# A change to a kernel

A Trainium2 kernel in Tile for eight cores. Each change is traced through the code before it is run; then its result is given, and at the end why.

## The inputs

From the reference program:

~~~python
kernel_name = 'mk_decoder_postln_d1_seqx_r8_6c7853'
~~~

The reference program's inputs, by name, type and shape, before any split over the cores:

~~~text
x: bfloat16 [32, 64, 256]
ctx_512: bfloat16 [32, 64, 64]
L0_attn_Wq: bfloat16 [256, 256]
L0_attn_bq: bfloat16 [256]
L0_attn_Wk: bfloat16 [256, 256]
L0_attn_bk: bfloat16 [256]
L0_attn_Wv: bfloat16 [256, 256]
L0_attn_bv: bfloat16 [256]
L0_attn_Wo: bfloat16 [256, 256]
L0_attn_bo: bfloat16 [256]
L0_attn_alibi_slopes: bfloat16 [16]
L0_ffn_gate_w: bfloat16 [64, 256]
L0_ffn_w_gate_up: bfloat16 [64, 352, 256]
L0_ffn_w_down: bfloat16 [64, 256, 176]
L0_ffn_ws_gate_up: bfloat16 [704, 256]
L0_ffn_ws_down: bfloat16 [256, 352]
~~~

## The kernel

This version passes the check below.

~~~python
import numpy as np
import concourse.bass as bass
from concourse import mybir
from concourse.kernels.custom_comms import mesh
BF = mybir.dt.bfloat16
F16 = mybir.dt.float16
F32 = mybir.dt.float32
ALU = mybir.AluOpType
AF = mybir.ActivationFunctionType
AX = mybir.AxisListType
C = 64
NEG = -30000.0
def input_shard_spec():
    ax = ("core_a", "core_b", "hbm")
    return {
        "x": (ax, None, None),
        "ctx_512": (ax, None, None),
        "L0_ffn_w_gate_up": (ax, None, None),
        "L0_ffn_w_down": (ax, None, None),
    }
def bc(ap, axis, n):
    u = ap.unsqueeze(axis)
    shape = list(u.shape)
    shape[axis] = n
    return u.broadcast_to(shape)
def np_bf16(a):
    import ml_dtypes
    return np.asarray(a, dtype=np.float32).astype(ml_dtypes.bfloat16)
def kernel(tc, ins, outs):
    nc = tc.nc
    G = [list(range(8))]
    V, S, PL, PE = nc.vector, nc.scalar, nc.gpsimd, nc.tensor
    p = np.arange(128)
    ident_np = np.eye(128)
    tri_np = (p[:, None] < p[None, :]).astype(np.float32)
    causal_np = np.where((p[:, None] % 64) >= np.arange(64)[None, :], 0.0, NEG).astype(np.float16)
    kmask_np = (p[:, None] // 8 % 4 == np.arange(4)[None, :]).astype(np.float32)
    words = np.concatenate([
        np_bf16(ident_np).view(np.uint16), np_bf16(tri_np).view(np.uint16),
        causal_np.view(np.uint16), kmask_np.view(np.uint16).reshape(128, 8)], 1)
    import ml_dtypes
    ctab = nc.inline_tensor(np.ascontiguousarray(words).view(ml_dtypes.bfloat16), name="ctab")
    aug = np.zeros((3, 2, 4, 4, 32), np.float32)
    aug[2, 0, :, :, 17] = 1.0
    aug[1, 1, :, :, 16] = 1.0
    pos = np.tile(np.arange(64), 4)
    posr_np = np.stack([np.ones(256), pos, -pos])
    rtab = nc.inline_tensor(np_bf16(np.concatenate([aug.reshape(3, 1024), posr_np], 1)), name="rtab")
    sel_np = (np.arange(64)[:, None, None] % 32 == np.arange(8)[None, :, None]) * np.ones((64, 8, 64))
    stab = nc.inline_tensor(np_bf16(sel_np.reshape(64, 512)), name="stab")
    with tc.sbuf_pool(name="sb", bufs=1) as sb, tc.sbuf_pool(name="wk", bufs=2) as wk, \
            tc.psum_pool(name="ps", bufs=6) as ps, tc.psum_pool(name="pa", bufs=1) as pa:
        def T(shape, dt, name, tag=None):
            return sb.tile(shape, dt, name=name, tag=tag or name)
        def PS(shape, dt, name):
            return ps.tile(shape, dt, name=name, tag="ps")
        def zero(eng, ap):
            eng.memset(ap, 0.0)
        xflat = ins["x"][:].rearrange("b s d -> (b s) d")
        dum = T([128, 8], F32, "dum")
        augt = T([128, 2, 4, 128], BF, "augt")
        posr = T([128, 256], BF, "posr")
        WqP = T([128, 2, 2, 512], BF, "WqP", tag="QT")
        V.memset(augt[:].rearrange("p a g c -> p (a g c)").bitcast(F32), 0.0)
        V.memset(posr[:].bitcast(F32), 0.0)
        V.memset(dum[:], 0.0)
        S.activation(dum[:, 0:1], dum[:, 1:2], AF.Tanh)
        x_tm = T([128, 2, 256], BF, "x_tm")
        nc.scalar.dma_start(out=x_tm[:], in_=xflat.rearrange("(t p) d -> p t d", p=128))
        WT = {n: T([128, 2, 256], BF, n + "T") for n in ("Wq", "Wk", "Wv", "Wo")}
        for n in ("Wq", "Wk", "Wv", "Wo"):
            nc.sync.dma_start_transpose(out=WT[n][:], in_=ins["L0_attn_" + n][:, :])
        ct = T([128, 328], BF, "ct")
        nc.scalar.dma_start(out=ct[:], in_=ctab[:, :])
        ident, tri = ct[:, 0:128], ct[:, 128:256]
        cmt = ct[:, 256:320].bitcast(F16)
        cft = ct[:, 320:328].bitcast(F32)
        nc.scalar.dma_start(out=augt[0:3].rearrange("p a g c -> p (a g c)"), in_=rtab[:, 0:1024])
        nc.scalar.dma_start(out=posr[0:3], in_=rtab[:, 1024:1280])
        bia = T([1, 5, 256], BF, "bia")
        for i, n in enumerate(("bq", "bk", "bv", "bo")):
            PL.dma_start(out=bia[:, i, :], in_=ins["L0_attn_" + n][:].rearrange("(o c) -> o c", o=1))
        PL.dma_start(out=bia[:, 4, 0:16], in_=ins["L0_attn_alibi_slopes"][:].rearrange("(o h) -> o h", o=1))
        ctx_dup = T([128, 4, 64], BF, "ctx_dup")
        cb2 = ins["ctx_512"][:].rearrange("b s d -> s b d")
        PL.dma_start(out=ctx_dup[0:64], in_=cb2)
        PL.dma_start(out=ctx_dup[64:128], in_=cb2)
        sel = T([64, 8, 64], BF, "sel")
        PL.dma_start(out=sel[:], in_=stab[:, :].rearrange("p (h k) -> p h k", h=8))
        gT = T([128, 2, 64], BF, "gT")
        nc.sync.dma_start_transpose(out=gT[:], in_=ins["L0_ffn_gate_w"][:, :])
        wsT = T([128, 2, 704], BF, "wsT")
        nc.sync.dma_start_transpose(out=wsT[:], in_=ins["L0_ffn_ws_gate_up"][:, :])
        wgT = T([128, 2, 2816], BF, "wgT")
        nc.sync.dma_start_transpose(out=wgT[:], in_=ins["L0_ffn_w_gate_up"][:].rearrange("e f h -> (e f) h"))
        wd_flat = ins["L0_ffn_w_down"][:].rearrange("e h f -> (e h f)")
        wd_rows = ins["L0_ffn_w_down"][:].rearrange("e h f -> (e h) f")
        wsd = T([128, 3, 256], BF, "wsd")
        for m, c0 in enumerate((0, 128, 224)):
            nc.sync.dma_start_transpose(out=wsd[:, m:m + 1, :], in_=ins["L0_ffn_ws_down"][:, c0:c0 + 128])
        wd1 = T([128, 1, 2048], BF, "wd1")
        nc.sync.dma_start_transpose(out=wd1[:], in_=wd_rows[:, 0:128])
        wd2e = T([128, 1, 1792], BF, "wd2e")
        nc.sync.dma_start_transpose(
            out=wd2e[:], in_=wd_flat[112:112 + 1792 * 176].rearrange("(r f) -> r f", f=176)[:, 0:128])
        wd2o = T([128, 1, 2048], BF, "wd2o")
        nc.sync.dma_start_transpose(out=wd2o[:], in_=wd_rows[:, 48:176])
        engs = mybir.EngineType
        with tc.manual_schedule(engines={engs.PE, engs.Activation, engs.DVE, engs.Pool}):
            zero(V, WqP[:].rearrange("p w k c -> p (w k c)").bitcast(F32))
            V_bd = T([128, 4, 8, 34], BF, "V_bd")
            zero(PL, V_bd[:].rearrange("p b m c -> p (b m c)").bitcast(F32))
            bvt = T([128, 2, 256], BF, "bvt")
            zero(PL, bvt[:].rearrange("p a c -> p (a c)").bitcast(F32))
            ctx_bd = T([128, 4, 8, 18], BF, "ctx_bd")
            zero(PL, ctx_bd[:].rearrange("p b m c -> p (b m c)").bitcast(F32))
            for tl, c in ((V_bd, 32), (ctx_bd, 16)):
                PL.memset(tl[0:64, :, :, c:c + 1], 1.0)
                PL.memset(tl[64:128, :, :, c + 1:c + 2], 1.0)
            mhalf = T([128, 2], F32, "mhalf")
            PL.memset(mhalf[:], -0.5)
            onesm = T([128, 128], BF, "onesm")
            PL.memset(onesm[:], 1.0)
            lg = T([128, 2, 66], F32, "lg")
            SENT = -3.0e38
            PL.memset(lg[:, :, 64:66], SENT)
            a16 = lambda i: augt[0:1, i].rearrange("p g (i c) -> p i g c", i=4)
            qkT = [T([128, 4, 256], BF, f"qkT{w}") for w in range(2)]
            xT = T([128, 2, 256], BF, "xT")
            xTp = PS([128, 2, 256], BF, "xTp")
            for t in range(2):
                for kt in range(2):
                    PE.transpose(xTp[:, kt, t * 128:(t + 1) * 128], x_tm[:, t, kt * 128:(kt + 1) * 128], ident)
            V.tensor_copy(xT[:], xTp[:])
            for w, n in enumerate(("Wq", "Wk")):
                for kt in range(2):
                    V.tensor_copy(
                        WqP[:, w, kt, :].rearrange("p (g i c) -> p g i c", g=4, i=4)[:, :, :, 0:16],
                        WT[n][:, kt, :].rearrange("p (i g c) -> p g i c", i=4, g=4))
                V.tensor_copy(a16(w)[:, :, :, 0:16], bia[:, w, :].rearrange("p (i g c) -> p i g c", i=4, g=4))
                V.tensor_copy(a16(w)[:, :, :, 16 + w], bia[:, 4, 0:16].rearrange("p (i g) -> p i g", i=4))
            V.tensor_copy(bvt[0:1], bia[:, 2:4, :])
            for w, n in enumerate(("Wq", "Wk")):
                for half in range(2):
                    pq = PS([128, 2, 256], F32, "pq")
                    for gg in range(2):
                        g = half * 2 + gg
                        for kt in range(2):
                            PE.matmul(pq[:, gg, :], lhsT=WqP[:, w, kt, g * 128:(g + 1) * 128], rhs=xT[:, kt, :],
                                      start=(kt == 0), stop=False)
                        PE.matmul(pq[:, gg, :], lhsT=augt[:, w, g, :], rhs=posr[:, :], start=False, stop=True)
                    if half == 0:
                        V.tensor_copy(qkT[w][:, 0:2, :], pq[:])
                    else:
                        S.copy(qkT[w][:, 2:4, :], pq[:])
            qT, kT = qkT
            Sb = [PS([128, 2, 4, 64], F32, f"S{i}") for i in range(4)]
            th = T([128, 2, 16, 64], F16, "th", tag="A0")
            for t in range(2):
                for g in range(4):
                    for bb in range(2):
                        b = 2 * t + bb
                        for i in range(4):
                            PE.matmul(Sb[i][bb * 64:bb * 64 + 64, t, g, :],
                                      lhsT=qT[32 * i:32 * i + 18, g, b * 64:(b + 1) * 64],
                                      rhs=kT[32 * i:32 * i + 18, g, b * 64:(b + 1) * 64],
                                      start=True, stop=True, skip_group_check=True)
                for i in range(4):
                    S.activation(th[:, t, 4 * i:4 * i + 4, :], Sb[i][:, t], AF.Tanh, scale=1.0 / 120.0)
            ctx_rep = T([128, 2, 8, 4, 8], BF, "ctx_rep")
            for t in range(2):
                for bb in range(2):
                    PL.tensor_copy(ctx_rep[bb * 64:bb * 64 + 64, t],
                                   bc(ctx_dup[bb * 64:bb * 64 + 64, 2 * t + bb, :].rearrange("p (g d) -> p g d", g=8), 2, 4))
            PL.tensor_copy(ctx_bd[0:64, :, :, 0:8], ctx_dup[0:64].rearrange("p b (g d) -> p b g d", g=8))
            PL.tensor_copy(ctx_bd[64:128, :, :, 8:16], ctx_dup[64:128].rearrange("p b (g d) -> p b g d", g=8))
            pv = PS([128, 4, 128], F32, "pv")
            for b in range(4):
                for h2 in range(2):
                    for kt in range(2):
                        PE.matmul(pv[h2 * 64:h2 * 64 + 64, b, :], lhsT=xT[:, kt, b * 64:(b + 1) * 64],
                                  rhs=WT["Wv"][:, kt, :].rearrange("p (m h c) -> p m h c", m=8, h=2)[:, :, h2, :],
                                  start=(kt == 0), stop=False, skip_group_check=True)
                    PE.matmul(pv[h2 * 64:h2 * 64 + 64, b, :], lhsT=posr[:, 0:64],
                              rhs=bvt[:, 0, :].rearrange("p (m h c) -> p m h c", m=8, h=2)[:, :, h2, :],
                              start=False, stop=True, skip_group_check=True)
            pvv = pv[:].rearrange("p b (m c) -> p b m c", m=8)
            S.copy(V_bd[0:64, :, :, 0:16], pvv[0:64])
            S.copy(V_bd[64:128, :, :, 16:32], pvv[64:128])
            pc = PS([128, 2, 2, 128], BF, "pc")
            for t in range(2):
                for hh in range(2):
                    PE.transpose(pc[:, t, hh, :], ctx_rep[:, t].rearrange("p g r d -> p (g r d)")[:, hh * 128:(hh + 1) * 128], ident)
            ctxT = T([128, 2, 2, 128], BF, "ctxT")
            S.copy(ctxT[:], pc[:])
            km = T([128, 2, 2, 4, 128], BF, "km")
            def make_km():
                for h in range(4):
                    V.tensor_scalar(km[:, :, :, h].rearrange("p t h c -> p (t h) c"),
                                    ctxT[:].rearrange("p t h c -> p (t h) c"), cft[:, h:h + 1], None, op0=ALU.mult)
            thm = T([128, 2, 16, 64], F16, "thm", tag="A1")
            mf = T([128, 2, 16, 32], F16, "mf")
            mx = T([128, 2, 16], F32, "mx")
            ths = T([128, 2, 16, 64], F16, "ths", tag="A2")
            Pm = T([128, 2, 16, 64], BF, "Pm", tag="A3")
            oTs = T([128, 2, 256], BF, "oTs")
            x1 = T([128, 2, 256], F32, "x1")
            x1b = T([128, 2, 256], BF, "x1b")
            x1T = T([128, 2, 256], BF, "x1T")
            r2 = T([128, 2, 256], F32, "r2")
            x2 = T([128, 2, 256], F32, "x2")
            x2b = T([128, 2, 256], BF, "x2b")
            x2l = T([128, 2, 256], BF, "x2l")
            x2T = T([128, 2, 256], BF, "x2T")
            t8 = T([128, 2, 8], F32, "t8")
            nm = T([128, 2], F32, "nm")
            ex = T([128, 2, 64], F32, "ex")
            Z = T([128, 2], F32, "Z")
            rep = T([128, 2, 66], F32, "rep")
            mask = T([128, 2, 64], BF, "mask")
            PL.memset(t8[:, :, :], SENT)
            iot = T([128, 2, C, 8], BF, "iot")
            PL.iota(iot[:], pattern=[[0, 2], [1, C], [0, 8]], base=1, channel_multiplier=0, allow_small_or_imprecise_dtypes=True)
            def ln_stats(r, nm_, t):
                st = T([128, 6], F32, f"{nm_}st{t}")
                mv = T([128, 2], F32, f"{nm_}mv{t}")
                ve = T([128, 1], F32, f"{nm_}ve{t}")
                rstd = T([128, 1], F32, f"{nm_}rstd{t}")
                V.bn_stats(st[:], r)
                V.bn_aggr(mv[:], st[:])
                V.tensor_scalar(ve[:], mv[:, 1:2], 1e-5, None, op0=ALU.add)
                PL.tensor_tensor(rstd[:], ve[:], mhalf[:, 0:1], op=ALU.pow)
                return mv, rstd
            def ln_apply(r, st, nm_, t, out_bf, out_f32=None):
                mv, rstd = st
                V.tensor_scalar(out_bf, r, mv[:, 0:1], rstd[:], op0=ALU.subtract, op1=ALU.mult)
                if out_f32 is not None:
                    nb = T([128, 1], F32, f"{nm_}nb{t}")
                    V.scalar_tensor_tensor(nb[:], mv[:, 0:1], -1.0, rstd[:], op0=ALU.mult, op1=ALU.mult)
                    S.activation(out_f32, r, AF.Identity, bias=nb[:], scale=rstd[:])
            nmxs = [T([128, 4, 32], BF, f"nmx{t}") for t in range(2)]
            for t in range(2):
                zero(PL, nmxs[t][:].rearrange("p i c -> p (i c)").bitcast(F32))
            def chain(t):
                V.tensor_tensor(thm[:, t], th[:, t], bc(cmt, 1, 16), op=ALU.add)
                V.tensor_tensor(mf[:, t], thm[:, t, :, 0:32], thm[:, t, :, 32:64], op=ALU.max)
                V.tensor_tensor(mf[:, t, :, 0:16], mf[:, t, :, 0:16], mf[:, t, :, 16:32], op=ALU.max)
                V.tensor_reduce(mx[:, t], mf[:, t, :, 0:16], axis=AX.X, op=ALU.max)
                V.tensor_tensor(ths[:, t], thm[:, t], bc(mx[:, t], 2, 64), op=ALU.subtract)
                S.activation(Pm[:, t], ths[:, t], AF.Exp, scale=30.0)
                yield
                pt = PS([128, 8, 128], BF, "pt")
                for m in range(8):
                    PE.transpose(pt[:, m, :], Pm[:, t, 2 * m:2 * m + 2, :].rearrange("p h k -> p (h k)"), ident)
                PT = wk.tile([128, 8, 128], BF, name="PT", tag="PT")
                V.tensor_copy(PT[:], pt[:])
                yield
                po = PS([128, 8, 34], F32, "po")
                for m in range(8):
                    for bb in range(2):
                        PE.matmul(po[bb * 64:bb * 64 + 64, m, :], lhsT=PT[:, m, bb * 64:bb * 64 + 64],
                                  rhs=V_bd[:, 2 * t + bb, m, :], start=True, stop=True, skip_group_check=True)
                rs = wk.tile([128, 8, 2], F32, name="rs", tag="rs")
                V.reciprocal(rs[:], po[:, :, 32:34])
                ob = wk.tile([128, 256], BF, name="ob", tag="ob")
                V.tensor_tensor(ob[:].rearrange("p (m h d) -> p m h d", m=8, h=2),
                                po[:, :, 0:32].rearrange("p m (h d) -> p m h d", h=2), bc(rs[:], 3, 16), op=ALU.mult)
                yield
                wo = PS([128, 256], F32, "wo")
                PE.matmul(wo[:], lhsT=ident, rhs=x_tm[:, t], start=True, stop=False)
                PE.matmul(wo[:], lhsT=posr[:, 0:128], rhs=bvt[:, 1, :], start=False, stop=False)
                pot = PS([128, 2, 128], BF, "pot")
                for kt in range(2):
                    PE.transpose(pot[:, kt, :], ob[:, kt * 128:(kt + 1) * 128], ident)
                V.tensor_copy(oTs[:, :, t * 128:(t + 1) * 128], pot[:])
                yield
                for kt in range(2):
                    PE.matmul(wo[:], lhsT=oTs[:, kt, t * 128:(t + 1) * 128], rhs=WT["Wo"][:, kt, :],
                              start=False, stop=(kt == 1))
                st = ln_stats(wo[:], "l1", t)
                yield
                ln_apply(wo[:], st, "l1", t, x1b[:, t], x1[:, t])
                x1Tp = PS([128, 2, 128], BF, "x1Tp")
                for hh in range(2):
                    PE.transpose(x1Tp[:, hh, :], x1b[:, t, hh * 128:(hh + 1) * 128], ident)
                V.tensor_copy(x1T[:, :, t * 128:(t + 1) * 128], x1Tp[:])
                yield
                nmx = nmxs[t]
                Px = T([128, 32, 64], BF, f"Px{t}", tag=f"Y{t}")
                pss = []
                for i in range(4):
                    if t == 1 and i >= 2:
                        pp = pa.tile([128, 2, 4, 64], F32, name=f"pss{t}{i}", tag=f"acc{i - 2}")
                    else:
                        pp = PS([128, 2, 4, 64], F32, "pss")
                    pss.append(pp)
                for hh in range(2):
                    for bb in range(2):
                        for i in range(4):
                            PE.matmul(pss[i][bb * 64:bb * 64 + 64, hh],
                                      lhsT=x1T[32 * i:32 * i + 32, hh, t * 128 + bb * 64:t * 128 + bb * 64 + 64],
                                      rhs=km[32 * i:32 * i + 32, t, hh, :, bb * 64:bb * 64 + 64],
                                      start=(hh == 0), stop=False, skip_group_check=True)
                PXT = T([128, 16, 128], BF, f"PXT{t}", tag=f"Y{2 + t}")
                flat = [p_[:].rearrange("p h r k -> p (h r) k") for p_ in pss]
                for hf in range(2):
                    for i in (2 * hf, 2 * hf + 1):
                        V.tensor_reduce(nmx[:, i, 0:8], flat[i], axis=AX.X, op=ALU.max, negate=True)
                    pnm = PS([64, 128], BF, "pnm")
                    PE.transpose(pnm[:], nmx[:, 2 * hf:2 * hf + 2, :].rearrange("p i c -> p (i c)"), ident)
                    yield
                    nmT = T([64, 128], BF, f"nmT{t}{hf}")
                    V.tensor_copy(nmT[:], pnm[:])
                    for i2 in range(2):
                        PE.matmul(flat[2 * hf + i2], lhsT=nmT[32 * i2:32 * i2 + 8, :], rhs=sel[32 * i2:32 * i2 + 8],
                                  start=False, stop=True, skip_group_check=True)
                    for i in (2 * hf, 2 * hf + 1):
                        S.activation(Px[:, i * 8:i * 8 + 8], flat[i], AF.Exp, scale=float(1.0 / np.sqrt(8.0)))
                yield
                for hf in range(2):
                    pt = PS([128, 8, 128], BF, "ptx")
                    for m in range(8):
                        PE.transpose(pt[:, m, :], Px[:, 16 * hf + 2 * m:16 * hf + 2 * m + 2, :].rearrange("p h k -> p (h k)"), ident)
                    if hf == 0:
                        V.tensor_copy(PXT[:, 8 * hf:8 * hf + 8], pt[:])
                    else:
                        S.copy(PXT[:, 8 * hf:8 * hf + 8], pt[:])
                    yield
                pox = PS([128, 16, 18], F32, "pox")
                for m in range(16):
                    i, hh, rp = m // 4, m // 2 % 2, m % 2
                    for bb in range(2):
                        PE.matmul(pox[bb * 64:bb * 64 + 64, hh * 8 + i * 2 + rp, :], lhsT=PXT[:, m, bb * 64:bb * 64 + 64],
                                  rhs=ctx_bd[:, 2 * t + bb, hh * 4 + i, :], start=True, stop=True, skip_group_check=True)
                rx = wk.tile([128, 16, 2], F32, name="rx", tag="rx")
                V.reciprocal(rx[:], pox[:, :, 16:18])
                xo = wk.tile([128, 256], F32, name="xo", tag="xo")
                V.tensor_tensor(xo[:].rearrange("p (m h d) -> p m h d", m=16, h=2),
                                pox[:, :, 0:16].rearrange("p m (h d) -> p m h d", h=2), bc(rx[:], 3, 8), op=ALU.mult)
                V.tensor_tensor(r2[:, t], xo[:], x1[:, t], op=ALU.add)
                st = ln_stats(r2[:, t], "l2", t)
                yield
                ln_apply(r2[:, t], st, "l2", t, x2b[:, t], x2[:, t])
                x2Tp = PS([128, 2, 128], BF, "x2Tp")
                for hh in range(2):
                    PE.transpose(x2Tp[:, hh, :], x2b[:, t, hh * 128:(hh + 1) * 128], ident)
                V.tensor_copy(x2T[:, :, t * 128:(t + 1) * 128], x2Tp[:])
                yield
                plg = PS([128, 64], F32, "plg")
                for hh in range(2):
                    PE.matmul(plg[:], lhsT=x2T[:, hh, t * 128:(t + 1) * 128], rhs=gT[:, hh, :], start=(hh == 0), stop=(hh == 1))
                V.tensor_copy(lg[:, t, 0:64], plg[:])
                t8r = T([128, 8], F32, f"t8r{t}")
                V.max(t8r[:], lg[:, t, 0:64])
                V.tensor_copy(t8[:, t, 0:6], t8r[:, 0:6])
                V.match_replace(rep[:, t, :], in_to_replace=t8[:, t, :], in_values=lg[:, t, :], imm_value=3.0e38)
                V.tensor_scalar(mask[:, t], rep[:, t, 0:64], 3.0e38, None, op0=ALU.is_equal)
                V.tensor_scalar(nm[:, t:t + 1], t8r[:, 0:1], -1.0, None, op0=ALU.mult)
                S.activation(ex[:, t, :], lg[:, t, 0:64], AF.Exp, bias=nm[:, t:t + 1], accum_out=Z[:, t:t + 1])
                yield
            pgs = {}
            def shared_up(t):
                for m, c0 in enumerate((0, 128, 224)):
                    if t == 0:
                        pgs[m] = PS([128, 2, 256], F32, "pgs")
                    for gu in range(2):
                        for hh in range(2):
                            PE.matmul(pgs[m][:, gu, t * 128:(t + 1) * 128], lhsT=wsT[:, hh, gu * 352 + c0:gu * 352 + c0 + 128],
                                      rhs=x2T[:, hh, t * 128:(t + 1) * 128], start=(hh == 0), stop=(hh == 1))
            chains = [chain(0), chain(1)]
            def step(t):
                next(chains[t], None)
            NSTEP = 14
            step(0)
            step(1)
            make_km()
            step(0)
            for k in range(2, NSTEP):
                step(0)
                if k == NSTEP - 1:
                    shared_up(0)
                step(1)
                if k == 7:
                    zero(PL, wsd[0:32, 2, :].bitcast(F32))
                    for ap in (wd2e[0:16, 0, :], wd2e[64:128, 0, :], wd2o[0:64, 0, :], wd2o[64:80, 0, :]):
                        zero(PL, ap.bitcast(F32))
            step(1)
            shared_up(1)
            for t in range(2):
                for _ in chains[t]:
                    raise AssertionError("chain not finished")
            S.activation(dum[:, 2:3], ex[:, 1, 0:1], AF.Silu)
            em = T([128, 2, 64], F32, "em")
            SS = T([128, 2], F32, "SS")
            den = T([128, 2], F32, "den")
            wgt = T([128, 2, 4, 2, 8], BF, "wgt")
            rank = T([128, 2, 4, 2, 8], BF, "rank")
            prk = PS([128, 2, 64], F32, "prk")
            PE.matmul(prk[:, 0, :], lhsT=tri, rhs=mask[:, 0, :], start=True, stop=True)
            PE.matmul(prk[:, 1, :], lhsT=tri, rhs=mask[:, 1, :], start=True, stop=False)
            PE.matmul(prk[:, 1, :], lhsT=onesm[:, :], rhs=mask[:, 0, :], start=False, stop=True)
            jes = lambda ap: ap.rearrange("p (s j e) -> p j e s", s=8, j=4)
            for t in range(2):
                V.scalar_tensor_tensor(rank[:, t], jes(prk[:, t]), 1.0, jes(mask[:, t]), op0=ALU.add, op1=ALU.mult)
            P = T([128, 2, 4, 2, C, 8], BF, "P")
            xsend = [T([128, 8, 2, 128], BF, f"xsend{j}", tag=f"XS{j}") for j in range(4)]
            xrecv = [T([128, 8, 2, 128], BF, f"xrecv{j}", tag=f"A{j}") for j in range(4)]
            ysend = [T([128, 8, 256], BF, f"ysend{j}", tag=f"XS{j}") for j in range(4)]
            yrecv = [T([128, 8, 256], BF, f"yrecv{j}", tag=f"Y{j}") for j in range(4)]
            sact = T([128, 3, 256], BF, "sact")
            QT = T([128, 2, 4, 8, 128], BF, "QT")
            acc = {}
            def make_p(j):
                for t in range(2):
                    V.tensor_tensor(P[:, t, j], iot[:], bc(rank[:, t, j], 2, C), op=ALU.is_equal)
            def dispatch(j):
                for hf in range(2):
                    for hh in range(2):
                        pd = PS([128, 4, 2, 64], F32, "pd")
                        for t in range(2):
                            PE.matmul(pd[:], lhsT=x2b[:, t, hh * 128:(hh + 1) * 128],
                                      rhs=P[:, t, j].rearrange("p e c s -> p s e c")[:, hf * 4:hf * 4 + 4],
                                      start=(t == 0), stop=(t == 1))
                        dst = xsend[j][:, hf * 4:hf * 4 + 4, hh, :]
                        src = pd[:].rearrange("p s e c -> p s (e c)")
                        if hh == 0 and hf == 0:
                            V.tensor_copy(dst, src)
                        else:
                            S.copy(dst, src)
                mesh.tile_mesh_alltoall_device(tc, xrecv[j][:].rearrange("p r h c -> p r (h c)"),
                                               xsend[j][:].rearrange("p r h c -> p r (h c)"),
                                               "R p S f -> S p R f", replica_groups=G, stream=f"x{j}")
            def shared_act():
                for m in range(3):
                    ssil = wk.tile([128, 256], BF, name="ssil", tag="ob")
                    S.activation(ssil[:], pgs[m][:, 0, :], AF.Silu)
                    V.tensor_tensor(sact[:, m, :], pgs[m][:, 1, :], ssil[:], op=ALU.mult)
            def shared_down():
                for t in range(2):
                    acc[t] = pa.tile([128, 256], F32, name=f"acc{t}", tag=f"acc{t}")
                    for m in range(3):
                        PE.matmul(acc[t][:], lhsT=sact[:, m, t * 128:(t + 1) * 128], rhs=wsd[:, m, :], start=(m == 0), stop=False,
                                  skip_group_check=True)
                    for r in (x2b, x2l):
                        PE.matmul(acc[t][:], lhsT=ident, rhs=r[:, t], start=False, stop=False, skip_group_check=True)
            Qs = {}
            def make_q(j):
                for t in range(2):
                    Q = wk.tile([128, 128, 8], BF, name="Q", tag="Q")
                    V.tensor_tensor(Q[:].rearrange("p (e c) s -> p e c s", e=2), P[:, t, j], bc(wgt[:, t, j], 2, C), op=ALU.mult)
                    Qs[t] = Q
            def make_qt(j):
                for t in range(2):
                    pq = PS([128, 8, 128], BF, "pqt")
                    for R in range(8):
                        PE.transpose(pq[:, R, :], Qs[t][:, :, R], ident)
                    S.copy(QT[:, t, j], pq[:])
                if j < 3:
                    make_q(j + 1)
            def combine(t, j):
                for R in range(8):
                    PE.matmul(acc[t][:], lhsT=QT[:, t, j, R, :], rhs=yrecv[j][:, R, :], start=False,
                              stop=(j == 3 and R == 7), skip_group_check=True)
            acts = {j: {} for j in range(4)}
            def glu(gu, tag):
                sg = wk.tile([128, 8, C], BF, name="sg", tag="sg")
                a = wk.tile([128, 8, C], BF, name=tag, tag=tag)
                S.activation(sg[:], gu[0][:], AF.Silu)
                V.tensor_tensor(a[:], gu[1][:], sg[:], op=ALU.mult)
                return a
            def up_rem(j):
                gu = []
                for k in range(2):
                    pg = PS([128, 8, C], F32, f"pr{k}")
                    for hh in range(2):
                        for e2 in range(2):
                            c0 = (2 * j + e2) * 352 + k * 176 + 112
                            PE.matmul(pg[e2 * 64:e2 * 64 + 64], lhsT=wgT[:, hh, c0:c0 + 64],
                                      rhs=xrecv[j][:, :, hh, e2 * 64:(e2 + 1) * 64], start=(hh == 0), stop=(hh == 1))
                    gu.append(pg)
                acts[j]["r"] = glu(gu, "a2")
            def up_main(j):
                for e2 in range(2):
                    e = 2 * j + e2
                    gu = []
                    for k in range(2):
                        pg = PS([128, 8, C], F32, f"pg{k}")
                        for hh in range(2):
                            PE.matmul(pg[:], lhsT=wgT[:, hh, e * 352 + k * 176:e * 352 + k * 176 + 128],
                                      rhs=xrecv[j][:, :, hh, e2 * 64:(e2 + 1) * 64], start=(hh == 0), stop=(hh == 1))
                        gu.append(pg)
                    acts[j][e2] = glu(gu, f"a1{e2}")
            def down(j):
                for rp in range(4):
                    py = PS([128, 2, 256], F32, "py")
                    for r2_ in range(2):
                        r = rp * 2 + r2_
                        for e2 in range(2):
                            e = 2 * j + e2
                            PE.matmul(py[e2 * 64:e2 * 64 + 64, r2_, :], lhsT=acts[j][e2][:, r, :], rhs=wd1[:, 0, e * 256:(e + 1) * 256],
                                      start=True, stop=False, skip_group_check=True)
                        for e2 in range(2):
                            e = 2 * j + e2
                            w2 = wd2e if e2 == 0 else wd2o
                            PE.matmul(py[e2 * 64:e2 * 64 + 64, r2_, :], lhsT=acts[j]["r"][:, r, :], rhs=w2[:, 0, e * 256:(e + 1) * 256],
                                      start=False, stop=True, skip_group_check=True)
                    if rp % 2 == 0:
                        V.tensor_copy(ysend[j][:, rp * 2:rp * 2 + 2, :], py[:])
                    else:
                        S.copy(ysend[j][:, rp * 2:rp * 2 + 2, :], py[:])
                mesh.tile_mesh_alltoall_device(tc, yrecv[j][:], ysend[j][:], "R p S f -> S p R f", replica_groups=G, stream=f"y{j}")
            o = outs[0][:].rearrange("b s d -> (b s) d").rearrange("(r t p) d -> t p r d", p=128, t=2)
            of = T([128, 2, 256], BF, "of")
            def finish(t):
                st = ln_stats(acc[t][:], "l3", t)
                ln_apply(acc[t][:], st, "l3", t, of[:, t])
                every = T([128, 8, 256], BF, f"every{t}")
                for p0 in (0, 64):
                    mesh.tile_mesh_allgather_device(tc, every[p0:p0 + 64], of[p0:p0 + 64, t], "R p f -> S p R f",
                                                    replica_groups=G, stream=f"o{t}{p0}")
                    (nc.sync if p0 == 0 else nc.scalar).dma_start(out=o[t][p0:p0 + 64], in_=every[p0:p0 + 64])
            make_p(0)
            for t in range(2):
                PL.tensor_tensor(x2l[:, t], x2[:, t], x2b[:, t], op=ALU.subtract)
            make_p(1)
            dispatch(0)
            make_p(2)
            dispatch(1)
            make_p(3)
            dispatch(2)
            V.tensor_tensor(em[:], ex[:], mask[:], op=ALU.mult)
            V.tensor_reduce(SS[:], em[:], axis=AX.X, op=ALU.add)
            V.scalar_tensor_tensor(den[:], Z[:], 1e-20, SS[:], op0=ALU.mult, op1=ALU.add)
            V.reciprocal(den[:], den[:])
            for t in range(2):
                V.tensor_scalar(wgt[:, t], jes(em[:, t]), den[:, t:t + 1], None, op0=ALU.mult)
            dispatch(3)
            make_q(0)
            shared_act()
            up_rem(0)
            up_main(0)
            shared_down()
            up_rem(1)
            up_main(1)
            make_qt(0)
            down(0)
            up_rem(2)
            up_main(2)
            make_qt(1)
            down(1)
            up_rem(3)
            up_main(3)
            make_qt(2)
            combine(0, 0)
            down(2)
            make_qt(3)
            down(3)
            for t, j in ((1, 0), (0, 1), (0, 2), (1, 1), (0, 3), (1, 2), (1, 3)):
                combine(t, j)
                if j == 3:
                    finish(t)
~~~

## The check

Each version is built for the chip and then run in the instruction-level simulator with its race detector on. The run must end, and the outputs must be finite and agree with the reference within bounds. A version can fail by a data race, a semaphore race, a deadlock, NaN or inf, wrong values, a read of memory that it has not written, or a refusal by the build. The simulator fills memory that was never written with NaN and refuses most reads of bytes that still belong to an earlier tile. Tile gives a tile its slot at its first write; tiles of one tag take their slots in the order in which the code first writes them, while other ready work may be reordered; a deadlock over slots is found when the kernel is built. The race detector takes semaphore waits and drains, with what follows from them, as order. Queue order serves between TensorE's matmuls and transposes, except in the row-tile case below; on another engine it does not order a compute instruction's write after an earlier compute instruction's read, whatever the distance. It also counts as data races, when nothing orders them, two engines on one PSUM bank and 32-partition quadrant, reads included; two matmuls from different row tiles of one tiling mode into one bank and quadrant; and two Pool instructions in which different Q7 cores both read or both write the same 16 partitions, the cores being counted from each operand's start partition. A wait on an engine's compute instruction covers its earlier compute instructions. Most reads of SBUF or PSUM bytes last written under another tensor's name are refused, padding included.

## Change 1, to the kernel above

~~~diff
--- before.py
+++ after.py
@@ -9,6 +9,7 @@
 AF = mybir.ActivationFunctionType
 AX = mybir.AxisListType
 C = 64
+CAP = 64
 NEG = -30000.0
 def input_shard_spec():
     ax = ("core_a", "core_b", "hbm")
@@ -35,17 +36,18 @@
     tri_np = (p[:, None] < p[None, :]).astype(np.float32)
     causal_np = np.where((p[:, None] % 64) >= np.arange(64)[None, :], 0.0, NEG).astype(np.float16)
     kmask_np = (p[:, None] // 8 % 4 == np.arange(4)[None, :]).astype(np.float32)
-    words = np.concatenate([
-        np_bf16(ident_np).view(np.uint16), np_bf16(tri_np).view(np.uint16),
-        causal_np.view(np.uint16), kmask_np.view(np.uint16).reshape(128, 8)], 1)
-    import ml_dtypes
-    ctab = nc.inline_tensor(np.ascontiguousarray(words).view(ml_dtypes.bfloat16), name="ctab")
-    aug = np.zeros((3, 2, 4, 4, 32), np.float32)
+    pos = np.tile(np.arange(64), 4)
+    posr_np = np.zeros((128, 256))
+    posr_np[0], posr_np[1], posr_np[2] = 1.0, pos, -pos
+    aug = np.zeros((128, 2, 4, 4, 32), np.float32)
     aug[2, 0, :, :, 17] = 1.0
     aug[1, 1, :, :, 16] = 1.0
-    pos = np.tile(np.arange(64), 4)
-    posr_np = np.stack([np.ones(256), pos, -pos])
-    rtab = nc.inline_tensor(np_bf16(np.concatenate([aug.reshape(3, 1024), posr_np], 1)), name="rtab")
+    import ml_dtypes
+    words = np.concatenate([
+        np_bf16(ident_np).view(np.uint16), np_bf16(tri_np).view(np.uint16), causal_np.view(np.uint16),
+        np_bf16(posr_np).view(np.uint16), kmask_np.view(np.uint16).reshape(128, 8)], 1)
+    ctab = nc.inline_tensor(np.ascontiguousarray(words).view(ml_dtypes.bfloat16), name="ctab")
+    rtab = nc.inline_tensor(np_bf16(aug.reshape(128, 1024)), name="rtab")
     sel_np = (np.arange(64)[:, None, None] % 32 == np.arange(8)[None, :, None]) * np.ones((64, 8, 64))
     stab = nc.inline_tensor(np_bf16(sel_np.reshape(64, 512)), name="stab")
     with tc.sbuf_pool(name="sb", bufs=1) as sb, tc.sbuf_pool(name="wk", bufs=2) as wk, \
@@ -59,24 +61,21 @@
         xflat = ins["x"][:].rearrange("b s d -> (b s) d")
         dum = T([128, 8], F32, "dum")
         augt = T([128, 2, 4, 128], BF, "augt")
-        posr = T([128, 256], BF, "posr")
         WqP = T([128, 2, 2, 512], BF, "WqP", tag="QT")
-        V.memset(augt[:].rearrange("p a g c -> p (a g c)").bitcast(F32), 0.0)
-        V.memset(posr[:].bitcast(F32), 0.0)
         V.memset(dum[:], 0.0)
-        S.activation(dum[:, 0:1], dum[:, 1:2], AF.Tanh)
         x_tm = T([128, 2, 256], BF, "x_tm")
         nc.scalar.dma_start(out=x_tm[:], in_=xflat.rearrange("(t p) d -> p t d", p=128))
         WT = {n: T([128, 2, 256], BF, n + "T") for n in ("Wq", "Wk", "Wv", "Wo")}
         for n in ("Wq", "Wk", "Wv", "Wo"):
             nc.sync.dma_start_transpose(out=WT[n][:], in_=ins["L0_attn_" + n][:, :])
-        ct = T([128, 328], BF, "ct")
+        ct = T([128, 584], BF, "ct")
         nc.scalar.dma_start(out=ct[:], in_=ctab[:, :])
         ident, tri = ct[:, 0:128], ct[:, 128:256]
         cmt = ct[:, 256:320].bitcast(F16)
-        cft = ct[:, 320:328].bitcast(F32)
-        nc.scalar.dma_start(out=augt[0:3].rearrange("p a g c -> p (a g c)"), in_=rtab[:, 0:1024])
-        nc.scalar.dma_start(out=posr[0:3], in_=rtab[:, 1024:1280])
+        posr = ct[:, 320:576]
+        cft = ct[:, 576:584].bitcast(F32)
+        nc.scalar.dma_start(out=augt[:].rearrange("p a g c -> p (a g c)"), in_=rtab[:, :])
+        S.activation(dum[:, 0:1], dum[:, 1:2], AF.Tanh)
         bia = T([1, 5, 256], BF, "bia")
         for i, n in enumerate(("bq", "bk", "bv", "bo")):
             PL.dma_start(out=bia[:, i, :], in_=ins["L0_attn_" + n][:].rearrange("(o c) -> o c", o=1))
@@ -148,7 +147,7 @@
                         for kt in range(2):
                             PE.matmul(pq[:, gg, :], lhsT=WqP[:, w, kt, g * 128:(g + 1) * 128], rhs=xT[:, kt, :],
                                       start=(kt == 0), stop=False)
-                        PE.matmul(pq[:, gg, :], lhsT=augt[:, w, g, :], rhs=posr[:, :], start=False, stop=True)
+                        PE.matmul(pq[:, gg, :], lhsT=augt[:, w, g, :], rhs=posr, start=False, stop=True)
                     if half == 0:
                         V.tensor_copy(qkT[w][:, 0:2, :], pq[:])
                     else:
@@ -402,6 +401,14 @@
             jes = lambda ap: ap.rearrange("p (s j e) -> p j e s", s=8, j=4)
             for t in range(2):
                 V.scalar_tensor_tensor(rank[:, t], jes(prk[:, t]), 1.0, jes(mask[:, t]), op0=ALU.add, op1=ALU.mult)
+            pcn = PS([128, 64], F32, "pcn")
+            for t in range(2):
+                PE.matmul(pcn[:], lhsT=onesm[:, :], rhs=mask[:, t, :], start=(t == 0), stop=(t == 1))
+            cnt = T([1, 64], BF, "cnt")
+            S.copy(cnt[:], pcn[0:1, :])
+            cnts = T([1, 8, 64], BF, "cnts")
+            mxc = T([1, 1], F32, "mxc")
+            mxi = T([1, 1], mybir.dt.int32, "mxi")
             P = T([128, 2, 4, 2, C, 8], BF, "P")
             xsend = [T([128, 8, 2, 128], BF, f"xsend{j}", tag=f"XS{j}") for j in range(4)]
             xrecv = [T([128, 8, 2, 128], BF, f"xrecv{j}", tag=f"A{j}") for j in range(4)]
@@ -410,9 +417,9 @@
             sact = T([128, 3, 256], BF, "sact")
             QT = T([128, 2, 4, 8, 128], BF, "QT")
             acc = {}
-            def make_p(j):
+            def make_p(j, rk):
                 for t in range(2):
-                    V.tensor_tensor(P[:, t, j], iot[:], bc(rank[:, t, j], 2, C), op=ALU.is_equal)
+                    V.tensor_tensor(P[:, t, j], iot[:], bc(rk[:, t, j], 2, C), op=ALU.is_equal)
             def dispatch(j):
                 for hf in range(2):
                     for hh in range(2):
@@ -455,12 +462,10 @@
                     for R in range(8):
                         PE.transpose(pq[:, R, :], Qs[t][:, :, R], ident)
                     S.copy(QT[:, t, j], pq[:])
-                if j < 3:
-                    make_q(j + 1)
-            def combine(t, j):
+            def combine(t, j, last=False):
                 for R in range(8):
                     PE.matmul(acc[t][:], lhsT=QT[:, t, j, R, :], rhs=yrecv[j][:, R, :], start=False,
-                              stop=(j == 3 and R == 7), skip_group_check=True)
+                              stop=(last and R == 7), skip_group_check=True)
             acts = {j: {} for j in range(4)}
             def glu(gu, tag):
                 sg = wk.tile([128, 8, C], BF, name="sg", tag="sg")
@@ -511,22 +516,22 @@
                 mesh.tile_mesh_alltoall_device(tc, yrecv[j][:], ysend[j][:], "R p S f -> S p R f", replica_groups=G, stream=f"y{j}")
             o = outs[0][:].rearrange("b s d -> (b s) d").rearrange("(r t p) d -> t p r d", p=128, t=2)
             of = T([128, 2, 256], BF, "of")
+            every = [T([128, 8, 256], BF, f"every{t}") for t in range(2)]
             def finish(t):
                 st = ln_stats(acc[t][:], "l3", t)
                 ln_apply(acc[t][:], st, "l3", t, of[:, t])
-                every = T([128, 8, 256], BF, f"every{t}")
-                for p0 in (0, 64):
-                    mesh.tile_mesh_allgather_device(tc, every[p0:p0 + 64], of[p0:p0 + 64, t], "R p f -> S p R f",
+                for p0, n in (((0, 128),) if t == 0 else ((0, 64), (64, 64))):
+                    mesh.tile_mesh_allgather_device(tc, every[t][p0:p0 + n], of[p0:p0 + n, t], "R p f -> S p R f",
                                                     replica_groups=G, stream=f"o{t}{p0}")
-                    (nc.sync if p0 == 0 else nc.scalar).dma_start(out=o[t][p0:p0 + 64], in_=every[p0:p0 + 64])
-            make_p(0)
+                    (nc.sync if p0 == 0 else nc.scalar).dma_start(out=o[t][p0:p0 + n], in_=every[t][p0:p0 + n])
+            make_p(0, rank)
             for t in range(2):
                 PL.tensor_tensor(x2l[:, t], x2[:, t], x2b[:, t], op=ALU.subtract)
-            make_p(1)
+            make_p(1, rank)
             dispatch(0)
-            make_p(2)
+            make_p(2, rank)
             dispatch(1)
-            make_p(3)
+            make_p(3, rank)
             dispatch(2)
             V.tensor_tensor(em[:], ex[:], mask[:], op=ALU.mult)
             V.tensor_reduce(SS[:], em[:], axis=AX.X, op=ALU.add)
@@ -536,6 +541,7 @@
                 V.tensor_scalar(wgt[:, t], jes(em[:, t]), den[:, t:t + 1], None, op0=ALU.mult)
             dispatch(3)
             make_q(0)
+            mesh.tile_mesh_allgather_device(tc, cnts[:], cnt[:], "R p f -> S p R f", replica_groups=G, stream="n")
             shared_act()
             up_rem(0)
             up_main(0)
@@ -543,19 +549,50 @@
             up_rem(1)
             up_main(1)
             make_qt(0)
+            make_q(1)
             down(0)
             up_rem(2)
             up_main(2)
             make_qt(1)
+            make_q(2)
             down(1)
             up_rem(3)
             up_main(3)
             make_qt(2)
+            make_q(3)
+            V.tensor_reduce(mxc[:], cnts[:].rearrange("p r e -> p (r e)"), axis=AX.X, op=ALU.max)
+            V.tensor_copy(mxi[:], mxc[:])
             combine(0, 0)
             down(2)
             make_qt(3)
             down(3)
             for t, j in ((1, 0), (0, 1), (0, 2), (1, 1), (0, 3), (1, 2), (1, 3)):
-                combine(t, j)
+                combine(t, j, j == 3)
                 if j == 3:
                     finish(t)
+            load = nc.values_load(mxi[0:1, 0:1], min_val=0, max_val=256)
+            rank2 = T([128, 2, 4, 2, 8], BF, "rank2")
+            def extra(n):
+                V.tensor_scalar(rank2[:].rearrange("p t j e s -> p (t j e s)"), rank[:].rearrange("p t j e s -> p (t j e s)"),
+                                -float(CAP * n), None, op0=ALU.add)
+                for j in range(4):
+                    xsend[j] = T([128, 8, 2, 128], BF, f"xs{n}{j}", tag=f"XS{j}")
+                    xrecv[j] = T([128, 8, 2, 128], BF, f"xr{n}{j}", tag=f"A{j}")
+                    make_p(j, rank2)
+                    dispatch(j)
+                    make_q(j)
+                    make_qt(j)
+                    up_rem(j)
+                    up_main(j)
+                    ysend[j] = T([128, 8, 256], BF, f"ys{n}{j}", tag=f"XS{j}")
+                    yrecv[j] = T([128, 8, 256], BF, f"yr{n}{j}", tag=f"Y{j}")
+                    down(j)
+                    for t in range(2):
+                        combine(t, j, j == 3)
+                for t in range(2):
+                    finish(t)
+                if (n + 1) * CAP < 256:
+                    with tc.If(load > (n + 1) * CAP):
+                        extra(n + 1)
+            with tc.If(load > CAP):
+                extra(1)
~~~

### Trace

1. Hunks in order.
- `CAP = 64` is added.
- The constant tables are rebuilt: `posr` moves into `ctab`, and `rtab` becomes a full 128 x 1024 table.
- Tile `posr` and the two memsets of `augt` and `posr` go. `ct` grows to 584 columns, `posr` is a slice of it, `augt` is loaded whole, and the Tanh warm-up moves later.
- `rhs=posr` replaces `posr[:, :]`.
- New PSUM tile `pcn` (tag `ps`); new tiles `cnt`, `cnts`, `mxc`, `mxi`.
- `make_p` takes the rank tile, `make_q(j + 1)` leaves `make_qt`, and `combine` takes `last`.
- `every` becomes two tiles made earlier. `finish(0)` gathers 128 partitions at once; `finish(1)` keeps two halves.
- An allgather on stream `n` is added, then a reduction, a cast and a register load.
- `extra(n)` is traced in nested `tc.If` blocks, for n = 1, 2, 3.

2. Constant layout. The words are 128 + 128 + 64 + 256 + 8 = 584, and the tile is `ct = T([128, 584], BF, "ct")`. The order in `words` is ident, tri, causal, posr, kmask, and the slices are 0:128, 128:256, 256:320, 320:576, 576:584. They agree. The fp32 view `cft` starts at byte 1152, a multiple of 4, which the Trainium skill's SBUF page requires for fp32.

3. With the memsets gone, are rows 3 to 127 of `augt` and `posr` written? `posr_np = np.zeros((128, 256))` fills rows 0, 1, 2, and `aug` has 128 rows with entries in rows 1 and 2. The DMA `out=augt[:]...in_=rtab[:, :]` covers 128 x 1024, all of `augt` (2 x 4 x 128 = 1024). Row 0 then takes the biases and slopes through `a16(w)`, written after that DMA in program order on the same tile, so Tile sets a wait. Every byte of both operands is written before the first matmul, and under the right name (`ct` for `posr`).

4. Does `posr` hold the same values for the other uses? `posr[:, 0:64]` and `posr[:, 0:128]` are lhsT with rhs `bvt`, whose rows 1 to 127 are zero from its Pool memset. The row of ones times `bvt[0]` gives the bias. Positions 0 to 63 are exact in bf16. The Tanh reads `dum`, which `V.memset(dum[:], 0.0)` still writes.

5. `pcn` and slots. Tag `ps` has six banks. At this point `pgs` holds three, `prk` one and `pcn` one, and `pd` can take the sixth. `prk` frees after the two `rank` ops and `pcn` after `S.copy(cnt[:], pcn[0:1, :])`, which depends only on the two matmuls. ACT before that copy has only the Silu warm-up on `ex`, which is ready. No cycle is seen. The matmuls sum `mask` over 256 tokens: start on t = 0, stop on t = 1, one group in its own bank. Counts reach at most 256, exact in bf16.

6. The count exchange. `cnt` is [1, 64] and `cnts` is [1, 8, 64], matching "R p f -> S p R f" with S folded as in the output gathers. The stream name `n` is new: none of the x, y or o streams has it. The body of the mesh helper is left out; whether it takes one partition is not shown by a printed line. `cnts` is read later by `V.tensor_reduce(mxc[:], cnts[:]...)`, a Tile-tracked read. Two free axes merge contiguously into 512. Output fp32, max, no low-precision sum. The copy to int32 is of an exact integer.

7. Can that reduction block DVE in a cycle? It stands after `make_q(3)` and before the DVE copies of `down(2)`. It waits for the peers' counts, which each core sends after `dispatch(3)`. A peer's send needs its `cnt`, written before `dispatch(0)`, and its own queue past `dispatch(3)`. No core's send depends on another core's `down(2)`, so the wait ends.

8. Moved `make_q`. Earlier, DVE saw `make_q(1)` at the end of `make_qt(0)`; now it is called directly after `make_qt(0)`, and likewise for 2 and 3. The order is identical. Tag `Q` has two slots, one for each t: `make_q(1)` waits for the transposes of `Qs` of j = 0, already issued on PE. No change.

9. `combine` with `last`. The main round calls `combine(0, 0)` with False, then `combine(t, j, j == 3)`. For t = 0 the order is j = 0, 1, 2, 3; for t = 1 likewise 0, 1, 2, 3. The stop flag lands on the same matmuls as before.

10. `finish(0)` at 128 partitions. `every[0][0:128]` and `of[0:128, 0]` are written whole by `ln_apply`; the output DMA covers `o[0][0:128]`. `finish(1)` covers 0:64 and 64:128. All output rows are written. The Trainium skill's DMA page favours 128 partitions; nothing there opposes this shape.

11. Register load. `values_load(mxi[0:1, 0:1], min_val=0, max_val=256)`: the value is a maximum of counts, within 0 to 256, and gathered, so it is equal on all eight cores. Branches therefore agree, and collectives inside an If cannot be entered by only some cores.

12. Is the If taken? Six experts are picked per token, 256 tokens, 64 experts, a mean of 24. The earlier version dropped ranks above 64 and agreed with the reference, so loads above 64 are unlikely. The block must still build.

13. Extra round, n = 1. `rank2 = rank - 64`: unselected entries become -64, first-round ones lie from -63 to 0, and ranks 65 to 128 map to 1 to 64. `iot` has base 1 and 64 values, so each slot is hit once. n = 2 and 3 reach 256; `(n + 1) * CAP < 256` stops recursion at n = 3. All values are exact in bf16.

14. Tags inside `extra`. `xs` takes tag XS{j} after the last read of the previous `ysend`; `xr` takes A{j} after `up_main(j)`; `yr` takes Y{j} after `combine`. Each earlier tile has finished its accesses by then in traced order, so no slot is held by a later access. `xs` is released by its alltoall before `ys` is written. PSUM demand per step matches the main round, with `pgs` long freed.

15. `acc` keeps accumulating after `finish`: the matmuls have `start=False`. The PSUM page says VectorE accesses leave the bits alone, so they remain set and the sums add. `acc0` and `acc1` are separate banks. The repeated `finish` tiles reuse one-slot tags whose readers have ended.

16. Space grows by `cnts` 1024, `cnt` 128, `rank2` 256 bytes and two tiny tiles, with `posr`'s 512 moved. The pools come to about 185 KiB by rough addition, below the 208 KiB usable; no fault.

17. Weighing. No race, unwritten read or wrong index was found. The riskiest access is the conditional reuse of the A, XS and Y slots by collectives in `tc.If`; it closes on equal `load` across cores and on the finished accesses in step 14. What remains open is the mesh helper's treatment of one partition and of conditional use, which no printed line settles. The forecast is a pass.

Verdict before the run: it passes the check (chance of passing: 66 in 100).

### Result

The version passed the check.

## Why change 1 passed

A near version deadlocked:

~~~text
concourse.bass_interp.DeadlockException: Deadlock detected!
Tile ysend0_811 (needed by I-1065, InstTensorCopy from kernel.py::513) is waiting for a slot of tag 'XS0' of pool 'sb' (bufs=1); all of that tag's slots are held by xsend0_803.
Tile pg0_1117 (needed by I-1118, InstMatmult from kernel.py::494) is waiting for a slot of tag 'ps' of pool 'ps' (bufs=6); all of that tag's slots are held by pr0_1103, pr1_1108, py_1056, py_1066, py_1076, py_1086.
If the tiles on a line above must be live at the same time, raise bufs= for their tag or give some of them another tag.
[cut]
~~~

From that version to this one:

~~~diff
--- before.py
+++ after.py
@@ -577,4 +577,6 @@
                                 -float(CAP * n), None, op0=ALU.add)
                 for j in range(4):
+                    xsend[j] = T([128, 8, 2, 128], BF, f"xs{n}{j}", tag=f"XS{j}")
+                    xrecv[j] = T([128, 8, 2, 128], BF, f"xr{n}{j}", tag=f"A{j}")
                     make_p(j, rank2)
                     dispatch(j)
@@ -583,4 +585,6 @@
                     up_rem(j)
                     up_main(j)
+                    ysend[j] = T([128, 8, 256], BF, f"ys{n}{j}", tag=f"XS{j}")
+                    yrecv[j] = T([128, 8, 256], BF, f"yr{n}{j}", tag=f"Y{j}")
                     down(j)
                     for t in range(2):
~~~

The easiest place to break is `extra(n)`, because each round brings two tiles per `j` onto the one-slot tag `XS{j}`: `xsend[j]` first, `ysend[j]` after it.

This version makes fresh ones each round: `xsend[j] = T([128, 8, 2, 128], BF, f"xs{n}{j}", tag=f"XS{j}")` before `dispatch(j)`, and `ysend[j] = T(..., f"ys{n}{j}", tag=f"XS{j}")` before `down(j)`. Each tile's accesses then end before the next tile of the tag is first written, so the slot passes along in code order.

The near version lacks those lines, so the extra round's `dispatch(j)` wrote the main round's `xsend[j]` again. That tile stayed live beyond the main `down(j)`, where `ysend0` needs the slot. The message says so: `ysend0_811` waits for tag 'XS0', held by `xsend0_803`.

Its second line is likely the consequence: four `py` tiles and two `pr` tiles hold all six `ps` slots, since the copies into `ysend0` cannot run.

The added `A{j}` and `Y{j}` lines are not named in the message. In the near version no later tile takes those tags from `xrecv` or `yrecv`, so they look unneeded for this fault; dropping them is not run.

Tile releases a tile's slot only after the last of its accesses; the message itself shows only that `xsend0_803` still held the slot. The build needs it whether or not the arm is taken.

On a chip. No chip run of this version is shown, and a pass in the simulator leaves that open.

The trace in hindsight. The forecast was right. Step 14 decided it: "Each earlier tile has finished its accesses by then in traced order", with the XS tag handed from `xs` to `ys`. It did not say that the fresh `T(...)` calls are what ends the earlier lifetimes.

One clause of step 10 is false: `ln_apply` writes only `of[:, t]`, while `every[0]` is written by the allgather. The step's conclusion still holds, since the gather covers all 128 partitions before the output DMA reads them. 

Steps 6, 7 and 17 rested on the left-out mesh helper. The pass settles that the build and the simulator accept its one-partition gather, and that the build accepts the collectives in `tc.If`. No printed line shows that an extra round was executed, so the values computed in those arms remain unproven.

To carry over. When a repeated round rewrites a tile of a one-slot tag and another tile of that tag is first written between the two uses, make a new tile for every turn of the slot, or raise bufs= or give some of them another tag as the message says, because rewriting the old tile keeps it live past the tile that needs its slot, even inside a `tc.If`.
